# A change to a kernel

A Trainium2 kernel in raw Bass. Each change is traced through the code before it is run; then its result is given, and at the end why.

## The inputs

The reference program's inputs, by name, type and shape:

~~~text
L0_attn_x: float32 [1, 2048, 128]
L0_attn_q_w: float32 [128, 128]
L0_attn_k_w: float32 [128, 128]
L0_attn_v_w: float32 [128, 128]
L0_attn_o_w: float32 [128, 128]
L0_attn_o_b: float32 [128]
L0_attn_unity_scale: float32 []
L0_ffn_W_exp: float32 [128, 512]
L0_ffn_b_exp: float32 [512]
L0_ffn_up_weights: float32 [9, 256, 2, 2]
L0_ffn_up_bias: float32 [512]
L0_ffn_down_weights: float32 [9, 256, 2, 2]
L0_ffn_W_con: float32 [512, 128]
L0_ffn_b_con: float32 [128]
L0_ffn_down_bias: float32 [128]
~~~

## The kernel

This version passes the check below. Parts that the changes do not touch are left out, as marked.

~~~python
from contextlib import ExitStack
import numpy as np
import concourse.bass as bass
from concourse import mybir
F32 = mybir.dt.float32
I32 = mybir.dt.int32
BF16 = mybir.dt.bfloat16
ACT = mybir.ActivationFunctionType
ALU = mybir.AluOpType
AX = mybir.AxisListType
P = 128
S = 2048
NT = S // P
QB = 512
NB = S // QB
TB = QB // P
HID = 512
NC = HID // P
STAGES = 9
NH = 16
D = 8
G = 4
NG = NH // G
STRIDE = 4
LOCAL = 8
KEYS = S // STRIDE
NCH = KEYS // P
PARTS = 3
PROD = PARTS * PARTS * D
ROWS = PROD + PARTS
W = 64
NW = QB // W
WIN = 3 * (W + 2 * LOCAL) // 4
WSTEP = 3 * W // 4
PADK = 3 * LOCAL // 4
LK = 3 * S // 4 + 2 * PADK + 32 - 2 * PADK
TK = 3 * P // 4
H_BANKS0 = (5, 6, 7, 4)
TWIN = TK + 2 * PADK
BW = (TB - 1) * TK + P
VC = 32
BIG = -1.0e30
EPS = 1e-5
SAFE = 40.0
SC = 2 * QB
NSTEP = 10
def program(nc, x, q_w, k_w, v_w, o_w, o_b, unity, w_exp, b_exp, up_w, up_b, dn_w, w_con, b_con, dn_b,
# ... lines 48 to 51 left out
    with ctx:
        def sb(name, shape, dt=F32):
            return ctx.enter_context(nc.sbuf_tensor(name, shape, dt))
        def sem(name):
            return ctx.enter_context(nc.semaphore(name))
        q_st = nc.dram_tensor("q_parts", [PARTS, PARTS, P, S], BF16, kind="Internal").ap()
        ks_st = nc.dram_tensor("k_strided_parts", [PARTS, PARTS, P, KEYS], BF16, kind="Internal").ap()
        kl_st = nc.dram_tensor("k_local_parts", [PARTS, PARTS, P, LK], BF16, kind="Internal").ap()
        m_st = nc.dram_tensor("neg_max_by_query", [PARTS, NB, NH * TB, P], BF16, kind="Internal").ap()
        v_st = nc.dram_tensor("v_local_by_key", [LK, NH * VC], F32, kind="Internal").ap()
        X = sb("resid", [P, NT, P])
        N_MASKS = 2
        FOLDS = 2 * 3 * STAGES + 1
        XN = sb("xnorm", [P, 2, TB, P])
        XT = sb("xnorm_t", [P, QB])
        GH = sb("gelu_h", [P, NC, QB])
        UPW = sb("up_folded", [P, HID])
        UPT = sb("fold_tmp", [P, 2, HID])
        DNR = sb("down_rows", [P, HID])
        DNW = sb("down_folded", [P, NC, P])
        WCON = sb("w_con_sb", [P, NC, P])
        ARENA = sb("probs_all", [P, 10 * SC])
        WROW = sb("weight_rows", [32 * PARTS, 2, HID])
        WRR = sb("weight_rest", [32 * PARTS, HID])
        WMID = sb("weight_mid", [32 * PARTS, HID], BF16)
        WPT = sb("weight_parts", [32 * PARTS, 2, HID], BF16)
        RSEL = sb("row_sel_sb", [32 * PARTS, 2 * STAGES], BF16)
        WBL = GH[0:NC, 0:4, :].rearrange("p c q -> p (c q)")[:, 0:(STAGES - 2) * HID // 2].rearrange(
            "p (s k) -> p s k", s=STAGES - 2)
        BB = sb("bias_blocks", [NC, 3, P])
        BR = sb("bias_row", [1, 3, HID])
        UBR = sb("up_bias_row", [1, HID])
        BUP = sb("bias_up", [P, NC])
        ONE = sb("ones", [1, P])
        YB = sb("ffn_bias", [P, 2, P])
        OBB = sb("o_bias", [P, P])
        STAT = sb("stats", [P, NT, 6])
        MV = sb("mean_var", [P, NT, 2])
        VE = sb("var_eps", [P, NT])
        RS = sb("rstd", [P, NT])
        ID = sb("ident_sb", [P, P])
        IDB = sb("identb_sb", [P, P], BF16)
        MK = sb("mask_k_sb", [P, P])
        MQ = sb("mask_q_sb", [P, NT, WIN], BF16)
        QW = sb("q_w_sb", [P, P])
        KW = sb("k_w_sb", [P, P])
        VW = sb("v_w_sb", [P, P])
        OW = sb("o_w_sb", [P, P])
        UN = sb("unity_sb", [P, 1])
        SG = sb("sigm", [P, 4])
        WROW2 = sb("weight_rows_last", [1, 2, 2 * HID])
        QK = [ARENA[:, o:o + 2 * QB] for o in (0, 2 * QB)]
        QKR = ARENA[:, 4 * QB:6 * QB]
        QKP = [ARENA[:, o:o + 3 * QB].bitcast(BF16).rearrange("p (i s) -> p i s", i=PARTS) for o in (6 * QB, 9 * QB)]
        SOF, LOF = QB, QB + P
        VN = sb("v_block", [P, 3, NH, VC])
        VS = sb("v_strided", [P, NCH, NH, VC])
        ZR = sb("zeros", [LK - PADK - 3 * S // 4, NH * VC])
        ZB = sb("zerosb", [P, LK - PADK - 3 * S // 4], BF16)
        XN2 = sb("xnorm2", [P, TB, P])
        XT2 = sb("xnorm2_t", [P, QB])
        XTR = sb("xnorm2_t_by_key", [P, QB])
        RSN = sb("rstd_tmp", [P, NT])
        SQ = sb("squares", [P, 2 * QB], BF16)
        HS = sb("head_sel_sb", [P, NH], BF16)
        NM = sb("norms", [NH, NB, 2])
        NX = sb("norms_max", [NH, 4])
        FLT = sb("bound_row", [1, 4])
        FLAG = sb("bounded", [1, 1], mybir.dt.int32)
        KS = sb("k_strided", [ROWS, NH, KEYS], BF16)
        QS = sb("q_slots", [ROWS, NG, G, QB], BF16)
        KL = sb("k_local", [ROWS, NG, G, BW], BF16)
        VL = sb("v_local", [P, NG, TB, G, VC])
        PE_ = ARENA[:, 0:8 * SC].rearrange("p (a h c q) -> p a h c q", a=2, h=G, c=2)
        PL = ARENA[:, 8 * SC:10 * SC].rearrange("p (h t q) -> p h t q", h=G, t=TB)
        OS = sb("o_sb", [P, QB])
        RD = sb("rden", [P, TB, G])
        CT = sb("ctx_rows", [P, TB, P])
        CTT = sb("ctx_t", [P, QB])
        MXS = sb("max_strided", [P, NH, TB])
        MXL = sb("max_local", [P, NH, TB])
        MX = sb("neg_max", [P, NH, TB])
        MT = sb("neg_max_t", [NH * TB, P])
        MR = sb("neg_max_rest", [NH * TB, P])
        MP = sb("neg_max_parts", [NH * TB, PARTS, P], BF16)
        PS = ctx.enter_context(nc.psum_tensor("ps", [P, 8, 512], F32))
# ... lines 138 to 141 left out
        v_zero = sem("v_zero")
        v_ones = sem("v_ones")
# ... lines 144 to 147 left out
        pads_out = sem("pads_out")
# ... lines 149 to 173 left out
        v_ready = sem("v_ready")
        split = sem("split")
        ks_out = sem("ks_out")
        kl_out = sem("kl_out")
        q_out = sem("q_out")
        pl_ready = sem("pl_ready")
        v_out = sem("v_out")
        sig = sem("sig")
        ld_ks = [sem(f"ld_ks{b}") for b in range(NB)]
        ld_mq = sem("ld_mq")
# ... lines 184 to 194 left out
        ld_q = [sem(f"ld_q{g}") for g in range(NG)]
# ... lines 196 to 214 left out
        DNF = UPW[:, :]
        def swapped(ap):
            ps, n, (step, two), s = ap.ap
            return bass.AP(ap.tensor, ap.offset + step, [ps, n, [-step, two], s])
        def head_rows(t, h, m, a, n):
            return t.rearrange("i j (d h) s -> (i j d) h s", h=NH)[:, h:h + m, a:a + n]
        def tripled(ap):
            return ap[:, None, :].to_broadcast([P, PARTS, ap.shape[1]])
        block = ctx.enter_context(nc.Block())
        @block.sync
        def _(sp):
# ... lines 226 to 239 left out
            sp.dma_start(OW[:, :], o_w).then_inc(ld_c, 16)
            sp.dma_start(UN[:, :], unity[None, :].partition_broadcast(P).rearrange("p a b -> p (a b)")).then_inc(ld_c, 16)
            sp.dma_start(YB[:, 0, :], b_con.partition_broadcast(P)).then_inc(ld_c, 16)
            sp.dma_start(YB[:, 1, :], dn_b.partition_broadcast(P)).then_inc(ld_c, 16)
# ... lines 244 to 247 left out
            sp.dma_start(HS[:, :], head_sel).then_inc(ld_c, 16)
            sp.dma_start(m_st, zeros_q).then_inc(pads_out, 16)
            sp.dma_start(KS[PROD:ROWS, :, :], ones_s).then_inc(pads_out, 16)
            sp.wait_ge(zero_set, N_MASKS)
            for a, n in ((0, PADK), (PADK + 3 * S // 4, LK - PADK - 3 * S // 4)):
                sp.dma_start(kl_st[:, :, :, a:a + n].rearrange("i j p k -> p (i j) k"),
                             ZB[:, None, 0:n].to_broadcast([P, PARTS * PARTS, n])).then_inc(pads_out, 16)
                sp.dma_start(v_st[a:a + n, :], ZR[0:n, :]).then_inc(pads_out, 16)
            sp.wait_ge(pads_out, 16 * 6)
            def load_strided(b):
                sp.wait_ge(ks_out, 16 * PARTS * (b + 1))
                sp.dma_start(KS[0:PROD, :, P * b:P * (b + 1)], head_rows(ks_st, 0, NH, P * b, P)).then_inc(ld_ks[b], 16)
            def load_slot(it, g, done):
                sp.dma_start(QS[0:PROD, g, :, :], head_rows(q_st, G * g, G, it * QB, QB)).then_inc(done, 16)
                sp.dma_start(KL[0:PROD, g, :, :], head_rows(kl_st, G * g, G, it * 3 * P, BW)).then_inc(done, 16)
            def load_max(it, g, done):
                sp.dma_start(QS[PROD:ROWS, g, :, :],
                             m_st[:, it, G * g * TB:(G * g + G) * TB, :].rearrange("i (h t) c -> i h (t c)", h=G)
                             ).then_inc(done, 16)
            def load_all(it, g):
                hs = slice(G * g, G * g + G)
                load_slot(it, g, ld_q[g])
                load_max(it, g, ld_q[g])
                sp.dma_start(KL[PROD:ROWS, g, :, :], ones_l[:, hs, it * 3 * P:it * 3 * P + BW]).then_inc(ld_q[g], 16)
                src = bass.AP(v_st.tensor, v_st.offset + it * 3 * P * NH * VC + G * g * VC,
                              [[NH * VC, TWIN], [TK * NH * VC, TB], [1, G * VC]])
                sp.dma_start(VL[0:TWIN, g, :, :, :].rearrange("p t h c -> p t (h c)"), src).then_inc(ld_q[g], 16)
            for b in range(NB):
                sp.wait_ge(split, 4 * b + 4)
                for j in range(PARTS):
                    sp.dma_start(ks_st[:, j, :, P * b:P * (b + 1)].rearrange("i p k -> p i k"),
                                 tripled(QKP[b % 2][:, j, SOF:LOF])).then_inc(ks_out, 16)
                for j in range(PARTS):
                    sp.dma_start(kl_st[:, j, :, PADK + 3 * P * b:PADK + 3 * P * (b + 1)].rearrange("i p k -> p i k"),
                                 tripled(QKP[b % 2][:, j, LOF:2 * QB])).then_inc(kl_out, 16)
                for i in range(PARTS):
                    sp.dma_start(q_st[i, :, :, QB * b:QB * (b + 1)].rearrange("j p s -> p j s"),
                                 tripled(QKP[b % 2][:, i, 0:QB])).then_inc(q_out, 16)
                sp.wait_ge(v_ready, 2 * b + 1)
                sp.dma_start(v_st[PADK + 3 * P * b:PADK + 3 * P * (b + 1), :].rearrange("(t p) c -> p t c", p=P),
                             VN[:, :, :, :].rearrange("p t h c -> p t (h c)")).then_inc(v_out, 16)
                if b:
                    load_strided(b - 1)
                if b == 2:
                    sp.wait_ge(kl_out, 16 * PARTS * 2)
                    sp.wait_ge(q_out, 16 * PARTS)
                    sp.wait_ge(v_out, 16 * 2)
                    sp.wait_ge(vl_zero, 1)
                    for g in range(NG):
                        load_all(0, g)
            load_strided(NB - 1)
            sp.wait_ge(flag_set, 1)
            with sp.If(sp.value_load(FLAG[0:1, 0:1], min_val=0, max_val=1) == 0):
                for g in range(NG):
                    sp.wait_ge(ld_q[g], 16 * 5)
                sp.wait_ge(kl_out, 16 * PARTS * NB)
                sp.wait_ge(q_out, 16 * PARTS * NB)
                for it in range(NB):
                    if it:
                        sp.wait_ge(mx_ps, 5 * TB * it)
                    for g in range(NG):
                        load_slot(it, g, ld_mq)
# ... lines 310 to 313 left out
                for g in range(NG):
                    load_slot(0, g, ld_mq)
                    load_max(0, g, ld_mq)
            sp.end_ifs()
            sp.wait_ge(kl_out, 16 * PARTS * NB)
            sp.wait_ge(q_out, 16 * PARTS * NB)
            sp.wait_ge(v_out, 16 * NB)
            for it in range(1, NB):
                for g in range(NG):
                    sp.wait_ge(o_ps, NG * (it - 1) + g + 1)
                    load_all(it, g)
# ... lines 325 to 329 left out
        def _(pool):
            for st in range(STAGES - 2):
                pool.dma_start(WBL[:, st, :], up_w[st].rearrange("(c k) a b -> c (k a b)", c=NC)).then_inc(ld_b, 16)
            pool.dma_start(WROW2[:, :, :], up_w[STAGES - 2:STAGES].rearrange("s k a b -> s (k a b)")[None, :, :]).then_inc(ld_b, 16)
            pool.dma_start(BB[:, 0, :], b_exp.rearrange("(c p) -> c p", c=NC)).then_inc(ld_b, 16)
            pool.dma_start(UBR[:, :], up_b[None, :]).then_inc(ld_b, 16)
            pool.memset(ZR[:, :], 0.0).then_inc(zero_set, 1)
            pool.memset(ZB[:, :], 0.0).then_inc(zero_set, 1)
            k = 0
            def stage(w4, y, z, t, s, parts):
                nonlocal k
                n = y.shape[1] // (2 * s)
                yv = y.rearrange("p (n i s) -> p n i s", n=n, i=2)
                zv = z.rearrange("p (n i s) -> p n i s", n=n, i=2)
                tv = t.rearrange("p (n i s) -> p n i s", n=n, i=2)
                wv = w4.rearrange("p (n s) c -> p n c s", n=n)
                pool.tensor_tensor(zv, yv, wv[:, :, 0:4:3, :], ALU.mult).then_inc(bias_fold, 1)
                pool.tensor_tensor(tv, swapped(yv), wv[:, :, 1:3, :], ALU.mult).then_inc(bias_fold, 1)
                k += 2
                pool.wait_ge(bias_fold, k)
                pool.tensor_tensor(z, z, t, ALU.add).then_inc(bias_fold, 1)
                k += 1
                pool.wait_ge(bias_fold, k)
            pool.wait_ge(ld_b, 16 * (STAGES + 1))
            a, b = 0, 1
            for st in range(STAGES - 2):
                stage(WBL[:, st, :].rearrange("p (k c) -> p k c", c=4), BB[:, a, :], BB[:, b, :], BB[:, 2, :], 2 ** st, NC)
                a, b = b, a
            for c in range(NC):
                pool.dma_start(BR[:, 0, c * P:(c + 1) * P], BB[c:c + 1, a, :]).then_inc(bias_move, 16)
            pool.wait_ge(bias_move, 16 * NC)
            a, b = 0, 1
            for st in range(STAGES - 2, STAGES):
                stage(WROW2[:, st - STAGES + 2, :].rearrange("p (k c) -> p k c", c=4), BR[:, a, :], BR[:, b, :], BR[:, 2, :], 2 ** st, 1)
                a, b = b, a
            assert a == 0
            pool.tensor_tensor(BR[:, 1, :], BR[:, 0, :], UBR[:, :], ALU.add).then_inc(bias_done, 1)
            pool.memset(VL[:, :, :, :, :].rearrange("p g w h c -> p (g w h c)"), 0.0).then_inc(vl_zero, 1)
            pool.memset(VN[:, :, :, :], 0.0).then_inc(v_zero, 1)
            pool.memset(VS[:, :, :, :], 0.0).then_inc(v_zero, 1)
            pool.wait_ge(v_zero, 2)
            pool.memset(VN[:, :, :, D:D + 1], 1.0).then_inc(v_ones, 1)
            pool.memset(VS[:, :, :, D:D + 1], 1.0).then_inc(v_ones, 1)
            for b in range(NB):
                pool.wait_ge(qk_ready, 3 * b + 3)
                if b:
                    pool.wait_ge(nm_ps, b)
                pool.tensor_tensor(SQ[:, :], QK[b % 2], QK[b % 2], ALU.mult).then_inc(sq_done, 1)
        @block.tensor
        def _(pe):
            pe.wait_ge(one_set, 1)
            def transpose_block(b):
                pe.wait_ge(xn_ready, b + 1)
                if b == 0:
                    pe.wait_ge(fold, 3 * STAGES + 1)
                else:
                    pe.wait_ge(xt_ready, b)
                for t in range(TB):
                    mm = pe.transpose(PS[:, 0 if b else 4, t * P:(t + 1) * P], XN[:, b % 2, t, :], ID[:, :])
                mm.then_inc(xt_ps, 1)
            def ffn_up(b, chunks=range(NC)):
                pe.wait_ge(xt_ready, b + 1)
                if 2 <= b < NB:
                    pe.wait_ge(qk_ready, 3 * (b - 1))
                    pe.wait_ge(v_ready, 2 * (b - 1))
                if b == NB - 1:
                    pe.wait_ge(nm_step, 2 * (b - 2))
                for c in chunks:
                    if b % NB:
                        pe.wait_ge(g_ready, NC * (b - 1) + c + 1)
                    pe.matmul(PS[:, H_BANKS0[c] if b == 0 else 1 + c, :], UPW2[:, c * P:(c + 1) * P], XT[:, :], start=True, stop=True).then_inc(h_ps, 1)
            for f in range(2):
                pe.wait_ge(w_split, 5 * (f + 1))
# ... lines 403 to 435 left out
            def ffn_down(b):
                if b == 0:
                    pe.wait_ge(dn_done, 1)
                pe.wait_ge(g_ready, NC * (b + 1))
                if b % NB:
                    pe.wait_ge(y_done, b)
                for t in range(TB):
                    for c in range(NC):
                        mm = pe.matmul(PS[:, 5, t * P:(t + 1) * P], GH[:, c, t * P:(t + 1) * P], DNW[:, c, :],
                                       start=(c == 0), stop=(c == NC - 1))
                mm.then_inc(y_ps, 1)
            def turn_rows(b):
                pe.wait_ge(qx_ready, b + 1)
                if b:
                    pe.wait_ge(qtr_ready, b)
                for t in range(TB):
                    mm = pe.transpose(PS[:, 6, t * P:(t + 1) * P], XN2[:, t, :], ID[:, :])
                mm.then_inc(qt_ps, 1)
            def qkv(b):
                pe.wait_ge(qt_ready, b + 1)
                if b:
                    pe.wait_ge(qk_ready, 3 * b)
                    pe.wait_ge(v_ready, 2 * b)
                pe.matmul(PS[:, 1, :], QW[:, :], XT2[:, :], start=True, stop=True).then_inc(qkv_ps, 1)
                pe.wait_ge(qtr_ready, b + 1)
                pe.matmul(PS[:, 2, :], KW[:, :], XTR[:, :], start=True, stop=True).then_inc(qkv_ps, 1)
                for t in range(TB):
                    mm = pe.matmul(PS[:, 3, t * P:(t + 1) * P], XTR[:, t * P:(t + 1) * P], VW[:, :], start=True, stop=True)
                mm.then_inc(qkv_ps, 1)
            def norm_sums(b):
                pe.wait_ge(sq_done, b + 1)
                if b:
                    pe.wait_ge(nm_step, 2 * b)
                pe.matmul(PS[0:NH, 4, :], HS[:, :], SQ[:, 0:QB], start=True, stop=True)
                pe.matmul(PS[0:NH, 7, :], HS[:, :], SQ[:, QB:2 * QB], start=True, stop=True).then_inc(nm_ps, 1)
            for b in range(NB + 1):
                if 0 < b < NB:
# ... lines 473 to 488 left out
            pe.wait_ge(qk_ready, 3 * NB)
            pe.wait_ge(v_ready, 2 * NB)
            pe.wait_ge(nm_step, 2 * NB + 3)
            pe.wait_ge(flag_set, 1)
            with pe.If(pe.value_load(FLAG[0:1, 0:1], min_val=0, max_val=1) == 0):
                for b in range(NB):
                    pe.wait_ge(ld_ks[b], 16)
                for it in range(NB):
                    pe.wait_ge(ld_mq, 16 * 2 * NG * (it + 1))
                    for t in range(TB):
                        for j in range(NG + 1):
# ... lines 500 to 505 left out
                            if j < NG:
                                for h in range(G):
                                    mm = pe.matmul(PS[:, half + h, :], QS[0:PROD, j, h, t * P:(t + 1) * P],
                                                   KS[0:PROD, G * j + h, :], start=True, stop=True)
# ... lines 510 to 528 left out
                pe.wait_ge(ld_mq, 16 * 2 * NG * NB + 16 * 3 * NG)
            pe.end_ifs()
            def scores(it, g, s):
                k = NSTEP * g + s
                if it or k >= 3:
                    pe.wait_ge(p_ready, NSTEP * NG * it + k - 2 if k >= 3 else NSTEP * NG * it)
                b0 = 2 * (k % 3)
                if s < 8:
                    pair, h = s // G, s % G
                    for c in range(2):
                        ch = 2 * pair + c
                        mm = pe.matmul(PS[:, b0 + c, :], KS[:, G * g + h, ch * P:(ch + 1) * P], QS[:, g, h, :],
                                       start=True, stop=True)
                else:
                    for c in range(2):
                        h = 2 * (s - 8) + c
                        for t in range(TB):
                            mm = pe.matmul(PS[:, b0 + c, t * P:(t + 1) * P], KL[:, g, h, t * TK:t * TK + P],
                                           QS[:, g, h, t * P:(t + 1) * P], start=True, stop=True)
                mm.then_inc(s_ps, 1)
# ... lines 549 to 561 left out
            def values_local(it, g):
                n = NG * it + g
                pe.wait_ge(pl_ready, 2 * n + 2)
                for t in range(TB):
                    for h in range(G):
                        mm = pe.matmul(PS[VC * h:VC * (h + 1), 6, t * P:(t + 1) * P], VL[:, g, t, h, :],
                                       PL[:, h, t, :], start=False, stop=True, skip_group_check=True)
                mm.then_inc(o_ps, 1)
            def turn(it, g):
                n = NG * it + g
                pe.wait_ge(o_sb, n + 1)
                if n:
                    pe.wait_ge(o_ctx, n)
                if g == 0 and it:
                    pe.wait_ge(x2_done, it)
                for t in range(TB):
                    mm = pe.transpose(PS[:, 7, t * P:(t + 1) * P], OS[:, t * P:(t + 1) * P], ID[:, :])
                mm.then_inc(ot_ps, 1)
            def ctx_turn(it):
                pe.wait_ge(o_ctx, NG * (it + 1))
                for t in range(TB):
                    mm = pe.transpose(PS[:, 7, t * P:(t + 1) * P], CT[:, t, :], ID[:, :])
                mm.then_inc(ct_ps, 1)
            def project(it):
                pe.wait_ge(ct_sb, it + 1)
                for t in range(TB):
                    mm = pe.matmul(PS[:, 7, t * P:(t + 1) * P], CTT[:, t * P:(t + 1) * P], OW[:, :], start=True, stop=True)
                mm.then_inc(op_ps, 1)
            for it in range(NB):
                for g in range(NG):
                    before = (it, g - 1) if g else (it - 1, NG - 1) if it else None
                    pe.wait_ge(ld_q[g], 16 * 5 * (it + 1))
                    for s in range(NSTEP):
                        if it == 0 and g == 0 and s in (0, G):
                            for c in range(2):
                                pe.wait_ge(ld_ks[2 * (s // G) + c], 16)
                        scores(it, g, s)
                        if before and s == 1:
# ... lines 600 to 629 left out
        def _(act):
            act.wait_ge(ld_c, 16 * 14)
            act.activation(SG[:, 0:1], UN[:, :], ACT.Exp, scale=-1.0).then_inc(sig, 1)
            def operand(b):
                act.wait_ge(xt_ps, b + 1)
                if b:
                    act.wait_ge(h_ps, NC * b)
                act.activation(XT[:, :], PS[:, 0 if b else 4, :], ACT.Copy).then_inc(xt_ready, 1)
            def gelu(b):
                for c in range(NC):
                    act.wait_ge(h_ps, NC * b + c + 1)
                    if b and c == 0:
                        act.wait_ge(y_ps, b)
                    if b == 0 and c == 0:
                        act.wait_ge(bias_t, 1)
                        act.activation(BUP[:, :], PS[:, 4, 0:NC], ACT.Copy).then_inc(bias_move2, 1)
                        act.wait_ge(bias_move2, 1)
                    act.activation(GH[:, c, :], PS[:, H_BANKS0[c] if b == 0 else 1 + c, :], ACT.Gelu, bias=BUP[:, c:c + 1]).then_inc(g_ready, 1)
            def qkv(b):
                q, sk, lk = QK[b % 2][:, 0:QB], QK[b % 2][:, SOF:LOF], QK[b % 2][:, LOF:2 * QB]
                act.wait_ge(qt_ps, b + 1)
                if b:
                    act.wait_ge(qkv_ps, 3 * b)
                act.activation(XT2[:, :], PS[:, 6, :], ACT.Copy).then_inc(qt_ready, 1)
                xs = PS[:, 6, :].rearrange("p (a r) -> p a r", r=STRIDE)
                act.activation(XTR[:, 0:P], xs[:, :, 0], ACT.Copy).then_inc(qtr_part, 1)
                act.activation(XTR[:, P:QB].rearrange("p (a r) -> p a r", r=STRIDE - 1), xs[:, :, 1:STRIDE],
                               ACT.Copy).then_inc(qtr_ready, 1)
                act.wait_ge(qkv_ps, 3 * b + 1)
                if b >= 2:
                    act.wait_ge(split, 4 * (b - 1))
                    act.wait_ge(sq_done, b - 1)
                act.activation(q, PS[:, 1, :], ACT.Copy, scale=SG[:, 2:3]).then_inc(qk_ready, 1)
                act.wait_ge(qkv_ps, 3 * b + 2)
                act.activation(sk, PS[:, 2, 0:P], ACT.Copy).then_inc(qk_ready, 1)
                act.activation(lk, PS[:, 2, P:QB], ACT.Copy).then_inc(qk_ready, 1)
                act.wait_ge(qkv_ps, 3 * b + 3)
                if b:
                    act.wait_ge(v_out, 16 * b)
                act.activation(VN[:, :, :, 0:D], PS[:, 3, P:QB].rearrange("p (t h d) -> p t h d", t=3, d=D),
                               ACT.Copy).then_inc(v_ready, 1)
                act.activation(VS[:, b, :, 0:D], PS[:, 3, 0:P].rearrange("p (h d) -> p h d", d=D),
                               ACT.Copy).then_inc(v_ready, 1)
            operand(0)
            for b in range(NB + 1):
# ... lines 675 to 678 left out
                if b == 1:
                    act.wait_ge(sig, 3)
                    act.wait_ge(v_ones, 2)
                if b >= 1:
                    qkv(b - 1)
            act.wait_ge(ks_out, 16 * PARTS * NB)
            act.wait_ge(kl_out, 16 * PARTS * NB)
            act.wait_ge(q_out, 16 * PARTS * NB)
            for it in range(NB):
                for g in range(NG):
                    u = NG * it + g
                    for s in range(NSTEP):
# ... lines 691 to 693 left out
                        if s < 8:
                            pair, h = s // G, s % G
                            if u and h == 0:
                                act.wait_ge(pv_half, 2 * (u - 1) + pair + 1)
                            act.activation(PE_[:, pair, h, :, :], PS[:, b0:b0 + 2, :], ACT.Exp).then_inc(p_ready, 1)
                        else:
                            if u:
                                act.wait_ge(o_ps, u)
                            h = 2 * (s - 8)
                            act.activation(PL[:, h:h + 2, :, :].rearrange("p h t q -> p h (t q)"),
                                           PS[:, b0:b0 + 2, :], ACT.Exp).then_inc(p_ready, 1)
            operand(NB)
            for b in range(NB, 2 * NB):
# ... lines 707 to 710 left out
        def _(dve):
            lnc = [0]
            def ln_link(ins):
                lnc[0] += 1
                ins.then_inc(ln_step, 1)
            def ln_next(ins):
                ln_link(ins)
                dve.wait_ge(ln_step, lnc[0])
            def layernorm(a, n):
# ... lines 720 to 729 left out
                for _ in range(3):
                    ln_next(dve.scalar_tensor_tensor(z, y, -0.5, y, ALU.mult, ALU.mult))
                    ln_next(dve.tensor_tensor(z, z, v, ALU.mult))
                    ln_next(dve.scalar_tensor_tensor(y, z, 1.5, y, ALU.add, ALU.mult))
            def normalize(b, xn, done):
                if done is xn_ready:
                    xn = xn[:, b % 2]
                for t in range(TB):
                    i = (b % NB) * TB + t
                    ins = dve.tensor_scalar(xn[:, t, :], X[:, i, :], MV[:, i, 0:1], RS[:, i:i + 1], ALU.subtract, ALU.mult)
                ins.then_inc(done, 1)
            def add_bias(b):
                ts = slice((b % NB) * TB, (b % NB) * TB + TB)
                dve.wait_ge(xn_ready, b + 1)
                bias = YB[:, 0:1, :].to_broadcast([P, TB, P])
                dve.scalar_tensor_tensor(X[:, ts, :], bias, 0.5, X[:, ts, :], ALU.mult, ALU.add).then_inc(r_ready, 1)
            dve.memset(WROW[:, :, :], 0.0).then_inc(w_zero, 1)
            dve.memset(ONE[:, :], 1.0).then_inc(one_set, 1)
            def split_weights(f):
                dve.wait_ge(ld_w[f], 16 * (PARTS + (f == 0)))
                dve.tensor_copy(WPT[:, f, :], WROW[:, f, :]).then_inc(w_split, 1)
                dve.wait_ge(w_split, 5 * f + 1)
                dve.tensor_tensor(WRR[:, :], WROW[:, f, :], WPT[:, f, :], ALU.subtract).then_inc(w_split, 1)
                dve.wait_ge(w_split, 5 * f + 2)
                dve.tensor_copy(WMID[:, :], WRR[:, :]).then_inc(w_split, 1)
                dve.wait_ge(w_split, 5 * f + 3)
                dve.tensor_copy(WPT[32:64, f, :], WMID[32:64, :]).then_inc(w_split, 1)
                dve.tensor_tensor(WPT[64:96, f, :], WRR[64:96, :], WMID[64:96, :], ALU.subtract).then_inc(w_split, 1)
            split_weights(0)
            fc = [0]
            def fold_link(ins):
                fc[0] += 1
                ins.then_inc(fold, 1)
# ... lines 763 to 793 left out
            dve.wait_ge(sig, 1)
            dve.tensor_scalar(SG[:, 1:2], SG[:, 0:1], float(np.sqrt(D)), float(np.sqrt(D)), ALU.mult, ALU.add).then_inc(sig, 1)
            dve.wait_ge(sig, 2)
            dve.reciprocal(SG[:, 2:3], SG[:, 1:2]).then_inc(sig, 1)
            dve.tensor_tensor(YB[:, 0, :], YB[:, 0, :], YB[:, 1, :], ALU.add).then_inc(r_ready, 1)
            dve.wait_ge(r_ready, 1)
            def ffn_ahead(b):
                dve.wait_ge(xt_ps, b)
                normalize(b + 1, XN, xn_ready)
            def ffn_sum(b):
                add_bias(b)
                dve.wait_ge(r_ready, b + 2)
                dve.wait_ge(y_ps, b + 1)
                ts = slice((b % NB) * TB, (b % NB) * TB + TB)
                dve.scalar_tensor_tensor(X[:, ts, :], PS[:, 5, :].rearrange("p (t d) -> p t d", t=TB), 0.5, X[:, ts, :],
                                         ALU.mult, ALU.add).then_inc(y_done, 1)
            def split_block(b):
                dve.wait_ge(qk_ready, 3 * b + 3)
                if b >= 2:
                    dve.wait_ge(ks_out, 16 * PARTS * (b - 1))
                    dve.wait_ge(kl_out, 16 * PARTS * (b - 1))
                    dve.wait_ge(q_out, 16 * 3 * (b - 1))
                x, p = QK[b % 2], QKP[b % 2]
                dve.tensor_copy(p[:, 0, :], x).then_inc(split, 1)
                dve.wait_ge(split, 4 * b + 1)
                dve.tensor_tensor(QKR, x, p[:, 0, :], ALU.subtract).then_inc(split, 1)
                dve.wait_ge(split, 4 * b + 2)
                dve.tensor_copy(p[:, 1, :], QKR).then_inc(split, 1)
                dve.wait_ge(split, 4 * b + 3)
                dve.tensor_tensor(p[:, 2, :], QKR, p[:, 1, :], ALU.subtract).then_inc(split, 1)
            def norms(b):
                dve.wait_ge(nm_ps, b + 1)
                dve.tensor_reduce(NM[:, b, 0:1], PS[0:NH, 4, :], AX.X, ALU.max).then_inc(nm_step, 1)
                dve.tensor_reduce(NM[:, b, 1:2], PS[0:NH, 7, :], AX.X, ALU.max).then_inc(nm_step, 1)
# ... lines 828 to 849 left out
            dve.wait_ge(nm_step, 2 * NB + 3)
            dve.tensor_scalar(FLAG[:, :], FLT[:, 0:1], SAFE * SAFE, None, ALU.is_le).then_inc(flag_set, 1)
            dve.wait_ge(flag_set, 1)
            with dve.If(dve.value_load(FLAG[0:1, 0:1], min_val=0, max_val=1) == 0):
# ... lines 854 to 898 left out
            def finish_block(it):
                ts = slice(it * TB, it * TB + TB)
                dve.tensor_tensor(X[:, ts, :], X[:, ts, :], OBB[:, None, :].to_broadcast([P, TB, P]), ALU.add).then_inc(r2_ready, 1)
                dve.wait_ge(ct_ps, it + 1)
                dve.tensor_copy(CTT[:, :], PS[:, 7, :]).then_inc(ct_sb, 1)
                dve.wait_ge(r2_ready, it + 1)
                dve.wait_ge(op_ps, it + 1)
                dve.tensor_tensor(X[:, ts, :], PS[:, 7, :].rearrange("p (t d) -> p t d", t=TB), X[:, ts, :],
                                  ALU.add).then_inc(x2_done, 1)
            def mask_local(it, g):
                n = NG * it + g
                for c in range(2):
                    dve.wait_ge(p_ready, NSTEP * n + 9 + c)
                    pl = PL[:, 2 * c:2 * c + 2, :, :].rearrange("p h t q -> p (h t) q")
                    dve.scalar_tensor_tensor(pl, pl, 3.0e38, MK[:, None, :].to_broadcast([P, 2 * TB, P]), ALU.min,
                                             ALU.mult).then_inc(pl_ready, 1)
# ... lines 915 to 937 left out
def constants():
    bf = mybir.dt.np(BF16)
# ... lines 940 to 943 left out
    keys = np.arange(P)
# ... lines 945 to 952 left out
    ones_l = np.ones((PARTS, NH, LK), np.float32)
    ones_l[:, :, :PADK] = 0.0
    ones_l[:, :, PADK + 3 * S // 4:] = 0.0
    return {
        "ident": np.eye(P, dtype=np.float32), "identb": np.eye(P).astype(bf),
        "mask_k": mask_k.astype(np.float32), "mask_q": mq.astype(bf), "head_sel": np.tile(np.eye(NH), (D, 1)).astype(bf),
        "row_sel": np.tile(np.eye(32)[:, :2 * STAGES], (PARTS, 1)).astype(bf),
        "ones_s": np.ones((PARTS, NH, KEYS)).astype(bf), "ones_l": ones_l.astype(bf),
        "zeros_q": np.zeros((PARTS, NB, NH * TB, P)).astype(bf),
    }
_INS = ["L0_attn_x", "L0_attn_q_w", "L0_attn_k_w", "L0_attn_v_w", "L0_attn_o_w", "L0_attn_o_b", "L0_attn_unity_scale",
        "L0_ffn_W_exp", "L0_ffn_b_exp", "L0_ffn_up_weights", "L0_ffn_up_bias", "L0_ffn_down_weights", "L0_ffn_W_con",
        "L0_ffn_b_con", "L0_ffn_down_bias"]
def kernel(**inputs):
# ... lines 967 to 976 left out
    for name, a in arrays.items():
        args.append(nc.dram_tensor(name, a.shape, mybir.dt.from_np(a.dtype), kind="ExternalInput").ap())
    args.append(nc.dram_tensor("out", (1, S, P), F32, kind="ExternalOutput").ap())
# ... lines 980 to 983 left out
~~~

## The check

Each version is built for the chip and then run in the instruction-level simulator with its race detector on. The run must end, and the outputs must be finite and agree with the reference within bounds. A version can fail by a data race, a semaphore race, a deadlock, NaN or inf, wrong values, a read of memory that it has not written, or a refusal by the build. The simulator fills memory that was never written with NaN and refuses most reads of bytes that still belong to an earlier tile.

## Change 1, to the kernel above

~~~diff
--- before.py
+++ after.py
@@ -36,6 +36,7 @@
 LK = 3 * S // 4 + 2 * PADK + 32 - 2 * PADK
 TK = 3 * P // 4
 H_BANKS0 = (5, 6, 7, 4)
+SLOT_LOADS = 2 * PARTS + 3
 TWIN = TK + 2 * PADK
 BW = (TB - 1) * TK + P
 VC = 32
@@ -54,9 +55,9 @@
             return ctx.enter_context(nc.sbuf_tensor(name, shape, dt))
         def sem(name):
             return ctx.enter_context(nc.semaphore(name))
-        q_st = nc.dram_tensor("q_parts", [PARTS, PARTS, P, S], BF16, kind="Internal").ap()
-        ks_st = nc.dram_tensor("k_strided_parts", [PARTS, PARTS, P, KEYS], BF16, kind="Internal").ap()
-        kl_st = nc.dram_tensor("k_local_parts", [PARTS, PARTS, P, LK], BF16, kind="Internal").ap()
+        q_st = nc.dram_tensor("q_parts", [NB, PARTS, P, QB], BF16, kind="Internal").ap()
+        ks_st = nc.dram_tensor("k_strided_parts", [NCH, PARTS, P, P], BF16, kind="Internal").ap()
+        kl_st = nc.dram_tensor("k_local_parts", [PARTS, P, LK], BF16, kind="Internal").ap()
         m_st = nc.dram_tensor("neg_max_by_query", [PARTS, NB, NH * TB, P], BF16, kind="Internal").ap()
         v_st = nc.dram_tensor("v_local_by_key", [LK, NH * VC], F32, kind="Internal").ap()
         X = sb("resid", [P, NT, P])
@@ -104,7 +105,7 @@
         QKR = ARENA[:, 4 * QB:6 * QB]
         QKP = [ARENA[:, o:o + 3 * QB].bitcast(BF16).rearrange("p (i s) -> p i s", i=PARTS) for o in (6 * QB, 9 * QB)]
         SOF, LOF = QB, QB + P
-        VN = sb("v_block", [P, 3, NH, VC])
+        VN = sb("v_block", [P, 2, 3, NH, VC])
         VS = sb("v_strided", [P, NCH, NH, VC])
         ZR = sb("zeros", [LK - PADK - 3 * S // 4, NH * VC])
         ZB = sb("zerosb", [P, LK - PADK - 3 * S // 4], BF16)
@@ -118,7 +119,7 @@
         NX = sb("norms_max", [NH, 4])
         FLT = sb("bound_row", [1, 4])
         FLAG = sb("bounded", [1, 1], mybir.dt.int32)
-        KS = sb("k_strided", [ROWS, NH, KEYS], BF16)
+        KS = sb("k_strided", [ROWS, NCH, NH, P], BF16)
         QS = sb("q_slots", [ROWS, NG, G, QB], BF16)
         KL = sb("k_local", [ROWS, NG, G, BW], BF16)
         VL = sb("v_local", [P, NG, TB, G, VC])
@@ -173,11 +174,11 @@
         qk_ready = sem("qk_ready")
         v_ready = sem("v_ready")
         split = sem("split")
-        ks_out = sem("ks_out")
-        kl_out = sem("kl_out")
-        q_out = sem("q_out")
+        ks_out = [sem(f"ks_out{b}") for b in range(NB)]
+        kl_out = [sem(f"kl_out{b}") for b in range(NB)]
+        q_out = [sem(f"q_out{b}") for b in range(NB)]
         pl_ready = sem("pl_ready")
-        v_out = sem("v_out")
+        v_out = [sem(f"v_out{b}") for b in range(NB)]
         sig = sem("sig")
         ld_ks = [sem(f"ld_ks{b}") for b in range(NB)]
         ld_mq = sem("ld_mq")
@@ -216,10 +217,6 @@
         def swapped(ap):
             ps, n, (step, two), s = ap.ap
             return bass.AP(ap.tensor, ap.offset + step, [ps, n, [-step, two], s])
-        def head_rows(t, h, m, a, n):
-            return t.rearrange("i j (d h) s -> (i j d) h s", h=NH)[:, h:h + m, a:a + n]
-        def tripled(ap):
-            return ap[:, None, :].to_broadcast([P, PARTS, ap.shape[1]])
         block = ctx.enter_context(nc.Block())
         @block.sync
         def _(sp):
@@ -247,81 +244,105 @@
             sp.dma_start(MQ[:, :, :], mask_q).then_inc(ld_c, 16)
             sp.dma_start(HS[:, :], head_sel).then_inc(ld_c, 16)
             sp.dma_start(m_st, zeros_q).then_inc(pads_out, 16)
-            sp.dma_start(KS[PROD:ROWS, :, :], ones_s).then_inc(pads_out, 16)
+            sp.dma_start(KS[PROD:ROWS, :, :, :], ones_s).then_inc(pads_out, 16)
             sp.wait_ge(zero_set, N_MASKS)
             for a, n in ((0, PADK), (PADK + 3 * S // 4, LK - PADK - 3 * S // 4)):
-                sp.dma_start(kl_st[:, :, :, a:a + n].rearrange("i j p k -> p (i j) k"),
-                             ZB[:, None, 0:n].to_broadcast([P, PARTS * PARTS, n])).then_inc(pads_out, 16)
+                sp.dma_start(kl_st[:, :, a:a + n].rearrange("j p k -> p j k"),
+                             ZB[:, None, 0:n].to_broadcast([P, PARTS, n])).then_inc(pads_out, 16)
                 sp.dma_start(v_st[a:a + n, :], ZR[0:n, :]).then_inc(pads_out, 16)
             sp.wait_ge(pads_out, 16 * 6)
             def load_strided(b):
-                sp.wait_ge(ks_out, 16 * PARTS * (b + 1))
-                sp.dma_start(KS[0:PROD, :, P * b:P * (b + 1)], head_rows(ks_st, 0, NH, P * b, P)).then_inc(ld_ks[b], 16)
-            def load_slot(it, g, done):
-                sp.dma_start(QS[0:PROD, g, :, :], head_rows(q_st, G * g, G, it * QB, QB)).then_inc(done, 16)
-                sp.dma_start(KL[0:PROD, g, :, :], head_rows(kl_st, G * g, G, it * 3 * P, BW)).then_inc(done, 16)
+                sp.wait_ge(ks_out[b], 16)
+                src = bass.AP(ks_st.tensor, ks_st.offset + b * PARTS * P * P,
+                              [[0, PARTS], [NH * P, PARTS * D], [1, NH * P]])
+                sp.dma_start(KS[0:PROD, b, :, :].rearrange("r h k -> r (h k)"), src).then_inc(ld_ks[b], 16)
+            def load_q(it, g, done):
+                for i in range(PARTS):
+                    src = bass.AP(q_st.tensor, q_st.offset + (it * PARTS + i) * P * QB + G * g * QB,
+                                  [[0, PARTS], [NH * QB, D], [1, G * QB]])
+                    rows = slice(i * PARTS * D, (i + 1) * PARTS * D)
+                    sp.dma_start(QS[rows, g, :, :].rearrange("r h s -> r (h s)"), src).then_inc(done, 16)
+            def load_k(it, g, done):
+                keys = kl_st.rearrange("j (d h) s -> (j d) h s", h=NH)[:, G * g:G * (g + 1), it * 3 * P:it * 3 * P + BW]
+                for i in range(PARTS):
+                    sp.dma_start(KL[i * PARTS * D:(i + 1) * PARTS * D, g, :, :], keys).then_inc(done, 16)
             def load_max(it, g, done):
                 sp.dma_start(QS[PROD:ROWS, g, :, :],
                              m_st[:, it, G * g * TB:(G * g + G) * TB, :].rearrange("i (h t) c -> i h (t c)", h=G)
                              ).then_inc(done, 16)
-            def load_all(it, g):
+            def load_ones(it, g):
                 hs = slice(G * g, G * g + G)
-                load_slot(it, g, ld_q[g])
-                load_max(it, g, ld_q[g])
                 sp.dma_start(KL[PROD:ROWS, g, :, :], ones_l[:, hs, it * 3 * P:it * 3 * P + BW]).then_inc(ld_q[g], 16)
+            def load_v(it, g):
                 src = bass.AP(v_st.tensor, v_st.offset + it * 3 * P * NH * VC + G * g * VC,
                               [[NH * VC, TWIN], [TK * NH * VC, TB], [1, G * VC]])
                 sp.dma_start(VL[0:TWIN, g, :, :, :].rearrange("p t h c -> p t (h c)"), src).then_inc(ld_q[g], 16)
             for b in range(NB):
                 sp.wait_ge(split, 4 * b + 4)
-                for j in range(PARTS):
-                    sp.dma_start(ks_st[:, j, :, P * b:P * (b + 1)].rearrange("i p k -> p i k"),
-                                 tripled(QKP[b % 2][:, j, SOF:LOF])).then_inc(ks_out, 16)
-                for j in range(PARTS):
-                    sp.dma_start(kl_st[:, j, :, PADK + 3 * P * b:PADK + 3 * P * (b + 1)].rearrange("i p k -> p i k"),
-                                 tripled(QKP[b % 2][:, j, LOF:2 * QB])).then_inc(kl_out, 16)
-                for i in range(PARTS):
-                    sp.dma_start(q_st[i, :, :, QB * b:QB * (b + 1)].rearrange("j p s -> p j s"),
-                                 tripled(QKP[b % 2][:, i, 0:QB])).then_inc(q_out, 16)
-                sp.wait_ge(v_ready, 2 * b + 1)
-                sp.dma_start(v_st[PADK + 3 * P * b:PADK + 3 * P * (b + 1), :].rearrange("(t p) c -> p t c", p=P),
-                             VN[:, :, :, :].rearrange("p t h c -> p t (h c)")).then_inc(v_out, 16)
-                if b:
-                    load_strided(b - 1)
+                sp.dma_start(ks_st[b].rearrange("j p k -> p j k"), QKP[b % 2][:, :, SOF:LOF]).then_inc(ks_out[b], 16)
+                sp.dma_start(kl_st[:, :, PADK + 3 * P * b:PADK + 3 * P * (b + 1)].rearrange("j p k -> p j k"),
+                             QKP[b % 2][:, :, LOF:2 * QB]).then_inc(kl_out[b], 16)
+                sp.dma_start(q_st[b].rearrange("i p s -> p i s"), QKP[b % 2][:, :, 0:QB]).then_inc(q_out[b], 16)
+                if b == 0:
+                    for g in range(NG):
+                        load_max(0, g, ld_q[g])
+                        load_ones(0, g)
+                if b == 1:
+                    load_strided(0)
+                    sp.wait_ge(q_out[0], 16)
+                    for g in range(NG):
+                        load_q(0, g, ld_q[g])
                 if b == 2:
-                    sp.wait_ge(kl_out, 16 * PARTS * 2)
-                    sp.wait_ge(q_out, 16 * PARTS)
-                    sp.wait_ge(v_out, 16 * 2)
+                    load_strided(1)
+                    for c in range(2):
+                        sp.wait_ge(kl_out[c], 16)
+                        sp.wait_ge(v_out[c], 16)
                     sp.wait_ge(vl_zero, 1)
-                    for g in range(NG):
-                        load_all(0, g)
-            load_strided(NB - 1)
+                    for g in range(NG // 2):
+                        load_k(0, g, ld_q[g])
+                        load_v(0, g)
+            load_strided(2)
+            load_strided(3)
+            for g in range(NG // 2, NG):
+                load_k(0, g, ld_q[g])
+                load_v(0, g)
             sp.wait_ge(flag_set, 1)
             with sp.If(sp.value_load(FLAG[0:1, 0:1], min_val=0, max_val=1) == 0):
                 for g in range(NG):
-                    sp.wait_ge(ld_q[g], 16 * 5)
-                sp.wait_ge(kl_out, 16 * PARTS * NB)
-                sp.wait_ge(q_out, 16 * PARTS * NB)
+                    sp.wait_ge(ld_q[g], 16 * SLOT_LOADS)
+                for b in range(NB):
+                    sp.wait_ge(kl_out[b], 16)
+                for b in range(NB):
+                    sp.wait_ge(q_out[b], 16)
                 for it in range(NB):
                     if it:
                         sp.wait_ge(mx_ps, 5 * TB * it)
                     for g in range(NG):
-                        load_slot(it, g, ld_mq)
+                        load_q(it, g, ld_mq)
+                        load_k(it, g, ld_mq)
                     sp.wait_ge(mt_step, 5 * it + 5)
                     sp.dma_start(m_st[:, it].rearrange("i r c -> r i c"), MP[:, :, :]).then_inc(mx_out, 16)
                 sp.wait_ge(mx_out, 16 * NB)
                 sp.wait_ge(mx_ps, 5 * TB * NB)
                 for g in range(NG):
-                    load_slot(0, g, ld_mq)
+                    load_q(0, g, ld_mq)
+                    load_k(0, g, ld_mq)
                     load_max(0, g, ld_mq)
             sp.end_ifs()
-            sp.wait_ge(kl_out, 16 * PARTS * NB)
-            sp.wait_ge(q_out, 16 * PARTS * NB)
-            sp.wait_ge(v_out, 16 * NB)
+            for b in range(NB):
+                sp.wait_ge(kl_out[b], 16)
+            for b in range(NB):
+                sp.wait_ge(q_out[b], 16)
+            for b in range(NB):
+                sp.wait_ge(v_out[b], 16)
             for it in range(1, NB):
                 for g in range(NG):
                     sp.wait_ge(o_ps, NG * (it - 1) + g + 1)
-                    load_all(it, g)
+                    load_q(it, g, ld_q[g])
+                    load_k(it, g, ld_q[g])
+                    load_max(it, g, ld_q[g])
+                    load_ones(it, g)
+                    load_v(it, g)
             for b in range(NB):
                 sp.wait_ge(y_done, NB + b + 1)
                 sp.dma_start(out_t[:, b * TB:(b + 1) * TB, :], X[:, b * TB:(b + 1) * TB, :]).then_inc(x_out, 16)
@@ -365,10 +386,10 @@
             assert a == 0
             pool.tensor_tensor(BR[:, 1, :], BR[:, 0, :], UBR[:, :], ALU.add).then_inc(bias_done, 1)
             pool.memset(VL[:, :, :, :, :].rearrange("p g w h c -> p (g w h c)"), 0.0).then_inc(vl_zero, 1)
-            pool.memset(VN[:, :, :, :], 0.0).then_inc(v_zero, 1)
+            pool.memset(VN[:, :, :, :, :], 0.0).then_inc(v_zero, 1)
             pool.memset(VS[:, :, :, :], 0.0).then_inc(v_zero, 1)
             pool.wait_ge(v_zero, 2)
-            pool.memset(VN[:, :, :, D:D + 1], 1.0).then_inc(v_ones, 1)
+            pool.memset(VN[:, :, :, :, D:D + 1], 1.0).then_inc(v_ones, 1)
             pool.memset(VS[:, :, :, D:D + 1], 1.0).then_inc(v_ones, 1)
             for b in range(NB):
                 pool.wait_ge(qk_ready, 3 * b + 3)
@@ -494,7 +515,7 @@
                 for b in range(NB):
                     pe.wait_ge(ld_ks[b], 16)
                 for it in range(NB):
-                    pe.wait_ge(ld_mq, 16 * 2 * NG * (it + 1))
+                    pe.wait_ge(ld_mq, 16 * 2 * PARTS * NG * (it + 1))
                     for t in range(TB):
                         for j in range(NG + 1):
                             n = 5 * TB * it + 5 * t + j
@@ -506,7 +527,7 @@
                             if j < NG:
                                 for h in range(G):
                                     mm = pe.matmul(PS[:, half + h, :], QS[0:PROD, j, h, t * P:(t + 1) * P],
-                                                   KS[0:PROD, G * j + h, :], start=True, stop=True)
+                                                   KS[0:PROD, :, G * j + h, :], start=True, stop=True)
                             else:
                                 for c in range(2):
                                     pe.matmul(PS[:, half + c, 0:8 * WIN], IDB[:, :],
@@ -526,7 +547,7 @@
                     pe.transpose(PS[0:NH * TB, 0, 0:P], MX[:, :, :].rearrange("p h t -> p (h t)"), ID[:, :]).then_inc(mt_ps, 1)
                 pe.wait_ge(mt_step, 5 * NB)
                 pe.wait_ge(mx_red, 5 * TB * NB)
-                pe.wait_ge(ld_mq, 16 * 2 * NG * NB + 16 * 3 * NG)
+                pe.wait_ge(ld_mq, 16 * (2 * PARTS * NG * NB + (2 * PARTS + 1) * NG))
             pe.end_ifs()
             def scores(it, g, s):
                 k = NSTEP * g + s
@@ -537,7 +558,7 @@
                     pair, h = s // G, s % G
                     for c in range(2):
                         ch = 2 * pair + c
-                        mm = pe.matmul(PS[:, b0 + c, :], KS[:, G * g + h, ch * P:(ch + 1) * P], QS[:, g, h, :],
+                        mm = pe.matmul(PS[:, b0 + c, :], KS[:, ch, G * g + h, :], QS[:, g, h, :],
                                        start=True, stop=True)
                 else:
                     for c in range(2):
@@ -590,7 +611,7 @@
             for it in range(NB):
                 for g in range(NG):
                     before = (it, g - 1) if g else (it - 1, NG - 1) if it else None
-                    pe.wait_ge(ld_q[g], 16 * 5 * (it + 1))
+                    pe.wait_ge(ld_q[g], 16 * SLOT_LOADS * (it + 1))
                     for s in range(NSTEP):
                         if it == 0 and g == 0 and s in (0, G):
                             for c in range(2):
@@ -664,12 +685,15 @@
                 act.activation(sk, PS[:, 2, 0:P], ACT.Copy).then_inc(qk_ready, 1)
                 act.activation(lk, PS[:, 2, P:QB], ACT.Copy).then_inc(qk_ready, 1)
                 act.wait_ge(qkv_ps, 3 * b + 3)
-                if b:
-                    act.wait_ge(v_out, 16 * b)
-                act.activation(VN[:, :, :, 0:D], PS[:, 3, P:QB].rearrange("p (t h d) -> p t h d", t=3, d=D),
+                if b >= 2:
+                    act.wait_ge(v_out[b - 2], 16)
+                act.activation(VN[:, b % 2, :, :, 0:D], PS[:, 3, P:QB].rearrange("p (t h d) -> p t h d", t=3, d=D),
                                ACT.Copy).then_inc(v_ready, 1)
                 act.activation(VS[:, b, :, 0:D], PS[:, 3, 0:P].rearrange("p (h d) -> p h d", d=D),
                                ACT.Copy).then_inc(v_ready, 1)
+                act.wait_ge(v_ready, 2 * b + 1)
+                act.dma_start(v_st[PADK + 3 * P * b:PADK + 3 * P * (b + 1), :].rearrange("(t p) c -> p t c", p=P),
+                              VN[:, b % 2].rearrange("p t h c -> p t (h c)")).then_inc(v_out[b], 16)
             operand(0)
             for b in range(NB + 1):
                 if b < NB:
@@ -681,9 +705,12 @@
                     act.wait_ge(v_ones, 2)
                 if b >= 1:
                     qkv(b - 1)
-            act.wait_ge(ks_out, 16 * PARTS * NB)
-            act.wait_ge(kl_out, 16 * PARTS * NB)
-            act.wait_ge(q_out, 16 * PARTS * NB)
+            for b in range(NB):
+                act.wait_ge(ks_out[b], 16)
+            for b in range(NB):
+                act.wait_ge(kl_out[b], 16)
+            for b in range(NB):
+                act.wait_ge(q_out[b], 16)
             for it in range(NB):
                 for g in range(NG):
                     u = NG * it + g
@@ -810,9 +837,9 @@
             def split_block(b):
                 dve.wait_ge(qk_ready, 3 * b + 3)
                 if b >= 2:
-                    dve.wait_ge(ks_out, 16 * PARTS * (b - 1))
-                    dve.wait_ge(kl_out, 16 * PARTS * (b - 1))
-                    dve.wait_ge(q_out, 16 * 3 * (b - 1))
+                    dve.wait_ge(ks_out[b - 2], 16)
+                    dve.wait_ge(kl_out[b - 2], 16)
+                    dve.wait_ge(q_out[b - 2], 16)
                 x, p = QK[b % 2], QKP[b % 2]
                 dve.tensor_copy(p[:, 0, :], x).then_inc(split, 1)
                 dve.wait_ge(split, 4 * b + 1)
@@ -957,7 +984,7 @@
         "ident": np.eye(P, dtype=np.float32), "identb": np.eye(P).astype(bf),
         "mask_k": mask_k.astype(np.float32), "mask_q": mq.astype(bf), "head_sel": np.tile(np.eye(NH), (D, 1)).astype(bf),
         "row_sel": np.tile(np.eye(32)[:, :2 * STAGES], (PARTS, 1)).astype(bf),
-        "ones_s": np.ones((PARTS, NH, KEYS)).astype(bf), "ones_l": ones_l.astype(bf),
+        "ones_s": np.ones((PARTS, NCH, NH, P)).astype(bf), "ones_l": ones_l.astype(bf),
         "zeros_q": np.zeros((PARTS, NB, NH * TB, P)).astype(bf),
     }
 _INS = ["L0_attn_x", "L0_attn_q_w", "L0_attn_k_w", "L0_attn_v_w", "L0_attn_o_w", "L0_attn_o_b", "L0_attn_unity_scale",
~~~

### Trace

1. Hunks in order.
- SLOT_LOADS = 2*3+3 = 9 is added.
- q_st becomes [NB, PARTS, P, QB], ks_st [NCH, PARTS, P, P], kl_st [PARTS, P, LK].
- VN gains a dimension of 2, and KS becomes [ROWS, NCH, NH, P].
- ks_out, kl_out, q_out and v_out become lists of four semaphores.
- head_rows and tripled are removed.
- SP: the pads, load_strided, load_q, load_k, load_ones and load_v change, as does the block loop's order. The v_st store leaves SP.
- Pool: the VN memsets cover both halves.
- PE: new ld_mq and ld_q counts and new KS indices.
- ACT: VN[:, b % 2], a wait on v_out[b-2], and the v_st DMA.
- ACT and DVE waits use the lists; ones_s is reshaped.

2. Row meaning. Before, row (i, j, d) of QS held q part i and the same row of KS held k part j, because q_st[i] was copied over j and ks_st[:, j] over i. Now load_strided reads `[[0, PARTS], [NH * P, PARTS * D], [1, NH * P]]` from b*49152. The second step is 2048, and eight of them make 16384 = P*P, exactly one part, so 24 rows run over (j, d) and the zero step repeats them for i. The last run of 2048 is (h, k), matching KS[., b, h, k]. For b=3 the last element is 3*49152 + 23*2048 + 2047 = 196607, the tensor's last. Values and bounds hold.

3. load_q: for i=2, it=3, g=3 the offset is (9+2)*65536 + 12*512. The d step is 16*512, and 7*8192 + 2047 stays within that part: 6144+57344+2047 = 65535. The zero step repeats over j, so rows 48..71 hold part 2 for j=0..2. Row and value agree with step 2.

4. load_k: "(j d) h s" merges since the j step is 128*LK = 8*16*LK. Its shape is [24, 4, 416], and KL[24i:24i+24, g] has the same. Columns for it=3 are 1152..1567, and LK = 1536+32 = 1568. In bounds. A DMA may start at partition 24 or 72; the passing code starts DMAs at PROD = 72, and these are not engine operands.

5. Are the DMA operands of steps 2 and 3 acceptable, with destination [72, 2048] against source [3, 24, 2048], and [24, 2048] against [3, 8, 2048]? Element counts agree: 147456 and 49152. The partition is dim 0 of the SBUF side only; the three-dimensional side is DRAM, and a source may repeat. The Trainium skill's page on DMA has the engine count chosen from both slowest dims, here 3 with 72 or 24, so k=3, a cost and not a fault. Whether the builder insists on equal shapes is not shown, and the Trainium skill does not say. This stays a residual risk.

6. PE operands: KS[:, ch, head, :] is [75, 128] as before, with key order ch*128+k. The fallback's `KS[0:PROD, :, G * j + h, :]` is [72, 4, 128] with steps 2048 and 1, streaming 512 columns into one bank in the old order. Dim 0 still steps one row, so the access pattern is legal, and the output is 512 fp32.

7. Space. VN grows by 6144 bytes. The printed tensors, in bytes: through ARENA 75776, through WROW2 110920, VN 12288 to 123208, VS, ZR and ZB to 133500, XN2, XT2, XTR, SQ and the small ones to 141856, KS, QS, KL and VL to 196128, and the rest to 204896. Usable space is about 208 KiB. About 8 KiB remains; lines 138 to 141 are left out and could hold another small tensor such as UPW2, probably 2048. Twelve more semaphores on a list of some tens stay under the 256 on the core, of which some are reserved.

8. Counts on ld_q[g] for it=0: load_max 1, load_ones 1, load_q 3, load_k 3, load_v 1, giving 9*16 = 144. PE waits 144*(it+1). Increments for it=1 are issued after o_ps reaches g+1, which PE raises after its wait for 144. The last is 576, so no increment of a later trip can fill an earlier wait. g=2,3 receive load_k and load_v after load_strided(3), still before flag_set.

9. ld_mq: six loads per group, 24 per it, matching 16*2*3*4. Trip it+1 issues after mx_ps 20*(it+1), which follows PE's wait. The end adds seven per group, matching (2*PARTS+1)*NG.

10. The moved v_st store. ACT writes VN[:, b%2], then VS, then waits v_ready >= 2b+1. ACT's queue is strict FIFO, so VN's increment is the first of the two, and the DMA then reads finished bytes. The zero and one columns of both halves are memset by Pool; `act.wait_ge(v_ones, 2)` stands before qkv(0), and Pool itself waited for v_zero 2. Reuse at b=2 waits v_out[0], at b=3 v_out[1], each raised only by its own DMA. Legal queue: ACT issues HWDGE.

11. Early loads on SP. At b=0, load_max reads m_st after the pads_out wait of 96, and six pad DMAs still exist. At b=1, load_q reads q_st[0] after q_out[0]; q_st[1] in flight is a disjoint block. At b=2, KL needs columns 0..415: pad 0..5, block 0 to 389, block 1 to 773, with kl_out[0] and [1] awaited. VL rows reach 3*96+108 = 396, with v_out[0] and [1] awaited, and vl_zero first. Blocks 2 and 3 begin at 774. No overlap.

12. Does removing SP's v_ready wait lose an ordering? VN's read is now ordered on ACT, and PE keeps its own v_ready waits for bank 3. VN is outside ARENA. QKP reuse in split_block(2) waits for all three stores of block 0. Exp into ARENA waits for all the stores, as before.

13. Could a cycle form? SP at b=2 needs split 12, hence qk_ready 9, hence ACT inside qkv(2). ACT there waits v_out[0], its own earlier DMA. SP's wait for v_out[1] depends on qkv(1), already issued. DVE at b=3 needs the stores SP issued at b=1, and SP's waits at b=1 are on its own DMAs. In the If, SP waits ld_q 144 after issuing all nine. All advance.

14. Fallback m_st writes follow the ld_q waits, so they cannot overtake load_max(0, g). For it>=1, load_q, load_k and load_v follow waits on all blocks. Left-out parts (constants, finish_unit, kernel, layernorm, stage, values) are not guessed at.

15. Weighing: indices, counts, reuse and bounds all close. The riskiest new access is ACT's DMA out of VN[:, b % 2], closed by `act.wait_ge(v_ready, 2 * b + 1)` and `act.wait_ge(v_out[b - 2], 16)`. What remains is the unequal-shape DMA of step 5, where a refusal is possible but not supported by any printed line. The forecast is a pass.

Verdict before the run: it passes the check (chance of passing: 84 in 100).

### Result

The version passed the check.

## Why change 1 passed

A near version failed with a semaphore race:

~~~text
SemaphoreRace: SP (I-101) waits for semaphore $139 ks_out >= 16, which can be met by SP (I-85) (incremented it to 16) and also by SP (I-97) (incremented it to 32): on hardware the wait may pass after either.
~~~

From that version to this one (the hunks that bear on the fault; 7 others are left out):

~~~diff
--- before.py
+++ after.py
@@ -175,9 +175,9 @@
         v_ready = sem("v_ready")
         split = sem("split")
-        ks_out = sem("ks_out")
-        kl_out = sem("kl_out")
-        q_out = sem("q_out")
+        ks_out = [sem(f"ks_out{b}") for b in range(NB)]
+        kl_out = [sem(f"kl_out{b}") for b in range(NB)]
+        q_out = [sem(f"q_out{b}") for b in range(NB)]
         pl_ready = sem("pl_ready")
-        v_out = sem("v_out")
+        v_out = [sem(f"v_out{b}") for b in range(NB)]
         sig = sem("sig")
         ld_ks = [sem(f"ld_ks{b}") for b in range(NB)]
@@ -253,5 +253,5 @@
             sp.wait_ge(pads_out, 16 * 6)
             def load_strided(b):
-                sp.wait_ge(ks_out, 16 * (b + 1))
+                sp.wait_ge(ks_out[b], 16)
                 src = bass.AP(ks_st.tensor, ks_st.offset + b * PARTS * P * P,
                               [[0, PARTS], [NH * P, PARTS * D], [1, NH * P]])
@@ -280,8 +280,8 @@
             for b in range(NB):
                 sp.wait_ge(split, 4 * b + 4)
-                sp.dma_start(ks_st[b].rearrange("j p k -> p j k"), QKP[b % 2][:, :, SOF:LOF]).then_inc(ks_out, 16)
+                sp.dma_start(ks_st[b].rearrange("j p k -> p j k"), QKP[b % 2][:, :, SOF:LOF]).then_inc(ks_out[b], 16)
                 sp.dma_start(kl_st[:, :, PADK + 3 * P * b:PADK + 3 * P * (b + 1)].rearrange("j p k -> p j k"),
-                             QKP[b % 2][:, :, LOF:2 * QB]).then_inc(kl_out, 16)
-                sp.dma_start(q_st[b].rearrange("i p s -> p i s"), QKP[b % 2][:, :, 0:QB]).then_inc(q_out, 16)
+                             QKP[b % 2][:, :, LOF:2 * QB]).then_inc(kl_out[b], 16)
+                sp.dma_start(q_st[b].rearrange("i p s -> p i s"), QKP[b % 2][:, :, 0:QB]).then_inc(q_out[b], 16)
                 if b == 0:
                     for g in range(NG):
~~~

The easiest place to break is the staging through DRAM. SP issues block 1's `ks_st` store, and only then does `load_strided(0)` wait for block 0's.

In the near version both stores raised one `ks_out` by 16, and the wait was `sp.wait_ge(ks_out, 16 * (b + 1))`, so 16 at b=0. The message says that SP (I-101) waiting for 16 can be met by I-85 (to 16) or by I-97 (to 32). In the printed lines only `load_strided` makes SP wait on `ks_out`, for 16 at b=0, and the stores that bring it to 16 and 32 are those of blocks 0 and 1.

The deciding rule comes from the message and from the Trainium skill's DMA page. The page says that two in-flight DMAs sharing a semaphore can fill each other's count, since each participating engine adds its own +1. `load_strided(0)` could then read unfinished `ks_st[0]`.

Here `then_inc(ks_out[b], 16)` and `sp.wait_ge(ks_out[b], 16)` give each store its own count, and only one DMA ever raises it. The `kl_out`, `q_out` and `v_out` lists do likewise.

The first kernel also issued block 1's stores before waiting for `16 * PARTS` on a shared `ks_out`. There SP first waited for `v_ready` >= 3, which ACT raises only after `v_out` >= 16, and SP issued that `v_st` store after block 0's `ks_st` stores. A DMA's increment lands only after the earlier writes of the same DMA engine, so this chain can order block 0's stores before the wait; the change drops it. The pass alone does not show that form to be safe on a chip (not run).

The trace in hindsight. No step examined the fault in `ks_out`. Step 10 states the deciding property, "each raised only by its own DMA", but for `v_out`. Step 12 asks whether removing SP's `v_ready` wait loses an ordering and misses the chain through `v_out` to the `ks_st` stores, which only the per-block semaphores make needless. Step 11 uses `q_out[0]` without saying why a shared count would fail, and step 15 ranks ACT's VN store as the riskiest access.

Step 13 is false in "SP's waits at b=1 are on its own DMAs". SP first waits for `split` >= 8, which DVE raises. DVE needs no store for that block, so no cycle follows.

Step 7 guessed at UPW2's size in left-out lines, and step 4 leaned on the passing code for DMA start partitions. The pass settles, for the build and simulator only, step 5's unequal-shape doubt and the space doubt.

To carry over. When stores are issued ahead of a wait for an earlier one, list every DMA that can already be in flight on the awaited semaphore. If a later block's store raises it too, that increment is ordered neither after the wait nor after the earlier store's increment, and no other chain orders the earlier store before the wait, a threshold below the total of both does not identify the earlier store.
